# A change to a kernel

A Trainium2 kernel in Tile for eight cores. Each change is traced through the code before it is run; then its result is given, and at the end why.

## The kernel

This version passes the check below. Lines that stand in the diff are not repeated here, as marked.

~~~python
import concourse.bass as bass
# ... lines 2 to 7 stand in the diff
ALU = mybir.AluOpType
AX = mybir.AxisListType
NB = 8
P = 128
# ... lines 12 to 17 stand in the diff
def kernel(tc, ins, outs):
    nc = tc.nc
    x, ctx = ins["x"], ins["ctx_1024"]
    out = outs[0]
    from contextlib import ExitStack
    with ExitStack() as es:
        es.enter_context(nc.allow_low_precision("bf16 operands"))
        es.enter_context(nc.allow_non_contiguous_dma("weight layouts"))
        cst = es.enter_context(tc.tile_pool(name="cst", bufs=1))
# ... lines 27 to 34 stand in the diff
        wkk = cst.tile([P, 2, 16, 16], BF, name="wkk")
        wv = cst.tile([P, 2, 16, 16], BF, name="wv")
        woT = cst.tile([P, 2, E], BF, name="woT")
        w1T = cst.tile([P, 2, HID], BF, name="w1T")
        w2T = cst.tile([P, 2, HID], BF, name="w2T")
        h1T = cst.tile([P, 8, HID], BF, name="h1T")
# ... lines 41 to 262 stand in the diff
                cc.wait_inc(cc.sems[b], inc, acquire=[every[:, b]])
        for b in range(NB):
            nc.sync.dma_start(out=ov[b], in_=every[:, b])
~~~

## The check

Each version is built for the chip and then run in the instruction-level simulator with its race detector on. The run must end, and the outputs must be finite and agree with the reference within bounds. A version can fail by a data race, a semaphore race, a deadlock, NaN or inf, wrong values, a read of memory that it has not written, or a refusal by the build. The simulator fills memory that was never written with NaN and refuses most reads of bytes that still belong to an earlier tile. Tile gives a tile its slot at its first write; tiles of one tag take their slots in the order in which the code first writes them, while other ready work may be reordered; a deadlock over slots is found when the kernel is built.

## Change 1, to the kernel above

~~~diff
--- before.py
+++ after.py
@@ -2,6 +2,7 @@
 import concourse.tile as tile
 from concourse import mybir
 from concourse.masks import make_identity
+import numpy as np
 BF = mybir.dt.bfloat16
 F32 = mybir.dt.float32
 ACT = mybir.ActivationFunctionType
@@ -12,6 +13,89 @@
 E = 256
 HID = 1024
 G = 2
+N = G * P
+NG = NB // G
+class Plan:
+    LAT = 0.18
+    def __init__(self):
+        self.ops, self.writers, self.users, self.ready = [], {}, {}, {}
+        self.bufs, self.tag_of = {}, {}
+    def tile(self, key, tag, bufs):
+        self.tag_of[key] = tag
+        self.bufs[tag] = bufs
+    def op(self, engs, due, reads, writes, table=None, lag=None, after=()):
+        i = len(self.ops)
+        deps = {}
+        for k in reads:
+            if k in self.ready:
+                deps[("t", k)] = self.ready[k]
+            for w in self.writers.get(k, ()):
+                deps[w] = max(deps.get(w, -9.0), -(lag or {}).get(k, 0.0))
+            self.users.setdefault(k, []).append(i)
+        for w in after:
+            deps[w] = max(deps.get(w, -9.0), 0.0)
+        for k in writes:
+            self.writers.setdefault(k, []).append(i)
+            self.users.setdefault(k, []).append(i)
+        alloc = [k for k in writes if k in self.tag_of and len(self.writers[k]) == 1]
+        self.ops.append(dict(engs=engs, due=due, deps=deps, table=table, alloc=alloc, i=i))
+        return i
+    def run(self):
+        n = len(self.ops)
+        free, table = {}, [None]
+        fin, eng_of, left, order = {}, {}, set(range(n)), []
+        seq = {}
+        def start(o):
+            t = 0.0
+            for d, lag in o["deps"].items():
+                if isinstance(d, tuple):
+                    t = max(t, lag)
+                    continue
+                if d not in fin:
+                    return None
+                t = max(t, fin[d] + lag, 0.0)
+            for k in o["alloc"]:
+                tag = self.tag_of[k]
+                s = seq.setdefault(tag, [])
+                if len(s) >= self.bufs[tag]:
+                    for u in self.users[s[-self.bufs[tag]]]:
+                        if u not in fin:
+                            return None
+                        t = max(t, fin[u] + self.LAT)
+            return t
+        while left:
+            best = None
+            cand = {}
+            for i in left:
+                o = self.ops[i]
+                t = start(o)
+                if t is None:
+                    continue
+                for e, (cost, _) in o["engs"].items():
+                    lat = 0.0
+                    for d in o["deps"]:
+                        if not isinstance(d, tuple) and d in eng_of and eng_of[d] != e:
+                            lat = self.LAT
+                    sw = o["table"] is not None and table[0] is not None and o["table"] != table[0]
+                    cand.setdefault(e, []).append((max(t + lat, free.get(e, 0.0)), o["due"] + (8.0 if sw else 0.0), i, cost + (1.3 if sw else 0.0)))
+            for e, cs in cand.items():
+                t0 = min(c[0] for c in cs)
+                c = min((c for c in cs if c[0] <= t0 + 0.12), key=lambda c: (c[1], c[2]))
+                if best is None or (c[0], c[1]) < best[0]:
+                    best = ((c[0], c[1]), e, c)
+            assert best is not None, "no piece can go next"
+            _, e, (t, _, i, cost) = best
+            o = self.ops[i]
+            if o["table"] is not None:
+                table[0] = o["table"]
+            for k in o["alloc"]:
+                seq.setdefault(self.tag_of[k], []).append(k)
+            fin[i] = t + cost
+            free[e] = t + cost
+            eng_of[i] = e
+            left.discard(i)
+            order.append((t, len(order), e, i))
+        return order, fin
 def input_shard_spec():
     s = (("core_a", "core_b", "hbm"), None, None)
     return {"x": s, "ctx_1024": s}
@@ -27,8 +111,7 @@
         wk = es.enter_context(tc.tile_pool(name="wk", bufs=2))
         fb = es.enter_context(tc.tile_pool(name="fb", bufs=2))
         psS = es.enter_context(tc.tile_pool(name="psS", bufs=1, space=bass.MemoryType.PSUM))
-        psF = es.enter_context(tc.tile_pool(name="psF", bufs=2, space=bass.MemoryType.PSUM))
-        psM = es.enter_context(tc.tile_pool(name="psM", bufs=2, space=bass.MemoryType.PSUM))
+        psA = es.enter_context(tc.tile_pool(name="psA", bufs=4, space=bass.MemoryType.PSUM))
         xs = cst.tile([P, NB, E], BF, name="xs")
         ctxT = cst.tile([P, 2, NB * P], BF, name="ctxT")
         wq = cst.tile([P, 2, 16, 16], BF, name="wq")
@@ -41,222 +124,333 @@
         h2T = cst.tile([P, 8, HID], BF, name="h2T")
         w3T = cst.tile([P, 8, E], BF, name="w3T")
         ctxf = ctx.rearrange("b s e -> (b s) e")
-        nc.scalar.dma_start(out=xs[:, 0, :], in_=x[0])
-        nc.sync.dma_start_transpose(out=ctxT[:, :, 0:P], in_=ctxf[0:P, :])
-        for c in range(2):
-            nc.scalar.dma_start(out=wq[:, c], in_=ins["L0_xattn_Wq"][:, c * P:(c + 1) * P, :].rearrange("h p d -> p h d"))
-            nc.gpsimd.dma_start(out=wkk[:, c], in_=ins["L0_xattn_Wk"][:, c * P:(c + 1) * P, :].rearrange("h p d -> p h d"))
-        for c in range(2):
-            nc.scalar.dma_start(out=wv[:, c], in_=ins["L0_xattn_Wv"][:, c * P:(c + 1) * P, :].rearrange("h p d -> p h d"))
-        nc.scalar.dma_start(out=xs[:, 1:NB, :], in_=x[1:NB].rearrange("b s e -> s b e"))
-        nc.sync.dma_start_transpose(out=woT[:, :, :], in_=ins["L0_xattn_Wo"][:, :])
-        nc.sync.dma_start_transpose(out=ctxT[:, :, P:2 * P], in_=ctxf[P:2 * P, :])
-        nc.sync.dma_start_transpose(out=w1T[:, :, :], in_=ins["L0_ffn_w1_w"][:, :])
-        nc.sync.dma_start_transpose(out=w2T[:, :, :], in_=ins["L0_ffn_w2_w"][:, :])
-        nc.sync.dma_start_transpose(out=ctxT[:, :, 2 * P:], in_=ctxf[2 * P:, :])
-        for c in range(4):
-            nc.sync.dma_start_transpose(out=h1T[:, :, c * 256:(c + 1) * 256], in_=ins["L0_ffn_h1_w"][c * 256:(c + 1) * 256, :])
-        for c in range(4):
-            nc.sync.dma_start_transpose(out=h2T[:, :, c * 256:(c + 1) * 256], in_=ins["L0_ffn_h2_w"][c * 256:(c + 1) * 256, :])
-        nc.sync.dma_start_transpose(out=w3T[:, :, :], in_=ins["L0_ffn_w3_w"][:, :])
-        ident = cst.tile([P, P], BF, name="ident")
-        make_identity(nc, ident[:])
-        ones_c = cst.tile([P, 16], BF, name="ones_c")
-        nc.gpsimd.memset(ones_c[:], 1.0)
-        parm = cst.tile([P, 2], F32, name="parm")
-        nc.gpsimd.memset(parm[:, 0:1], 1.0)
-        nc.gpsimd.memset(parm[:, 1:2], 0.0)
-        for i in range(1, 8):
-            for par in range(2):
-                nc.gpsimd.affine_select(out=parm[:, par:par + 1], in_=parm[:, par:par + 1], compare_op=ALU.is_gt,
-                                        fill=float((i % 2) == par), base=16 * i, pattern=[[0, 1]], channel_multiplier=-1)
-        onehot = cst.tile([P, 4, P], BF, name="onehot")
-        nc.gpsimd.memset(onehot[:], 0.0)
-        for r in range(4):
-            nc.gpsimd.affine_select(out=onehot[:], in_=onehot[:], compare_op=ALU.not_equal, fill=-1.0,
-                                    base=-36 * r, pattern=[[-1, 4], [0, P]], channel_multiplier=1)
-        negh = cst.tile([P, NB], F32, name="negh")
-        nc.gpsimd.memset(negh[:], -0.5)
-        vaug, mrep = [], []
-        for i in range(2):
-            v = cst.tile([P, 16, 17], BF, name=f"vaug{i}")
-            nc.gpsimd.memset(v[:, :, 16:17], 1.0)
-            vaug.append(v)
-            m = cst.tile([P, 4, 32], BF, name=f"mrep{i}")
-            nc.gpsimd.memset(m[:], 0.0)
-            mrep.append(m)
-        sraw = cst.tile([32, P], BF, name="sraw")
-        for i, n in enumerate(("w1", "w2", "h1", "h2")):
-            nc.gpsimd.dma_start(out=sraw[8 * i:8 * i + 8, :], in_=ins[f"L0_ffn_{n}_s"].rearrange("(t p) -> t p", p=P))
-        scl = cst.tile([P, 32], F32, name="scl")
-        ps = psM.tile([P, 32], BF, name="ps_scl", tag="m")
-        nc.tensor.transpose(ps[:], sraw[:], ident[0:32, 0:32])
-        nc.vector.tensor_copy(scl[:], ps[:])
+        rows = np.arange(P)
+        tab = np.zeros((P, 8), np.float32)
+        tab[:, 0] = (rows // 16) % 2 == 0
+        tab[:, 1] = (rows // 16) % 2 == 1
+        for k in range(4):
+            tab[:, 2 + k] = -1.0 * (rows % 32 == 4 * (rows // 32) + k)
+        tabd = nc.inline_tensor(tab)
+        tabs = cst.tile([P, 8], F32, name="tabs")
         def bcast(ap, n):
             return ap.rearrange("(o n) -> o n", o=1).broadcast_to([P, n])
         gx = cst.tile([P, 1], BF, name="gx")
         gf = cst.tile([P, 1], BF, name="gf")
         bo_b = cst.tile([P, E], BF, name="bo_b")
         s3_b = cst.tile([P, E], BF, name="s3_b")
-        nc.gpsimd.dma_start(out=gx[:], in_=bcast(ins["g_xattn"], 1))
-        nc.gpsimd.dma_start(out=gf[:], in_=bcast(ins["g_ffn"], 1))
-        nc.gpsimd.dma_start(out=bo_b[:], in_=bcast(ins["L0_xattn_bo"], E))
-        nc.gpsimd.dma_start(out=s3_b[:], in_=bcast(ins["L0_ffn_w3_s"], E))
+        sraw = cst.tile([32, P], BF, name="sraw")
+        nc.sync.dma_start(out=xs[:, 0, :], in_=x[0])
+        nc.scalar.dma_start(out=xs[:, 1, :], in_=x[1])
+        nc.sync.dma_start(out=tabs[:], in_=tabd[:, :])
+        for c in range(2):
+            nc.scalar.dma_start(out=wq[:, c], in_=ins["L0_xattn_Wq"][:, c * P:(c + 1) * P, :].rearrange("h p d -> p h d"))
+        nc.sync.dma_start_transpose(out=ctxT[:, :, 0:2 * P], in_=ctxf[0:2 * P, :])
+        for c in range(2):
+            nc.scalar.dma_start(out=wkk[:, c], in_=ins["L0_xattn_Wk"][:, c * P:(c + 1) * P, :].rearrange("h p d -> p h d"))
+        nc.sync.dma_start(out=gx[:], in_=bcast(ins["g_xattn"], 1))
+        for c in range(2):
+            nc.sync.dma_start(out=wv[:, c], in_=ins["L0_xattn_Wv"][:, c * P:(c + 1) * P, :].rearrange("h p d -> p h d"))
+        nc.sync.dma_start(out=bo_b[:], in_=bcast(ins["L0_xattn_bo"], E))
+        nc.sync.dma_start(out=xs[:, 2:4, :], in_=x[2:4].rearrange("b s e -> s b e"))
+        nc.sync.dma_start_transpose(out=ctxT[:, :, 2 * P:4 * P], in_=ctxf[2 * P:4 * P, :])
+        nc.sync.dma_start_transpose(out=woT[:, :, :], in_=ins["L0_xattn_Wo"][:, :])
+        for i, n in enumerate(("w1", "w2", "h1", "h2")):
+            nc.sync.dma_start(out=sraw[8 * i:8 * i + 8, :], in_=ins[f"L0_ffn_{n}_s"].rearrange("(t p) -> t p", p=P))
+        nc.sync.dma_start_transpose(out=w1T[:, :, :], in_=ins["L0_ffn_w1_w"][:, :])
+        nc.sync.dma_start_transpose(out=w2T[:, :, :], in_=ins["L0_ffn_w2_w"][:, :])
+        for c in range(4):
+            nc.sync.dma_start_transpose(out=h1T[:, :, c * 256:(c + 1) * 256], in_=ins["L0_ffn_h1_w"][c * 256:(c + 1) * 256, :])
+        for c in range(4):
+            nc.sync.dma_start_transpose(out=h2T[:, :, c * 256:(c + 1) * 256], in_=ins["L0_ffn_h2_w"][c * 256:(c + 1) * 256, :])
+        nc.sync.dma_start_transpose(out=w3T[:, :, :], in_=ins["L0_ffn_w3_w"][:, :])
+        nc.sync.dma_start_transpose(out=ctxT[:, :, 4 * P:], in_=ctxf[4 * P:, :])
+        nc.sync.dma_start(out=xs[:, 4:NB, :], in_=x[4:NB].rearrange("b s e -> s b e"))
+        nc.sync.dma_start(out=gf[:], in_=bcast(ins["g_ffn"], 1))
+        nc.sync.dma_start(out=s3_b[:], in_=bcast(ins["L0_ffn_w3_s"], E))
+        negt = cst.tile([P, 1], F32, name="negt")
+        nc.gpsimd.memset(negt[:], -0.5)
+        ident = cst.tile([P, P], BF, name="ident")
+        make_identity(nc, ident[:])
+        cmask = cst.tile([P, P], BF, name="cmask")
+        nc.gpsimd.memset(cmask[:], 0.0)
+        nc.gpsimd.affine_select(out=cmask[:], in_=cmask[:], compare_op=ALU.is_ge, fill=-1e30, base=0,
+                                pattern=[[-1, P]], channel_multiplier=1)
+        pmask = cst.tile([P, P], BF, name="pmask")
+        nc.gpsimd.memset(pmask[:], 3e38)
+        nc.gpsimd.affine_select(out=pmask[:], in_=pmask[:], compare_op=ALU.is_ge, fill=0.0, base=0,
+                                pattern=[[1, P]], channel_multiplier=-1)
+        parm = tabs[:, 0:2]
+        negh = negt[:, 0:1]
+        onehot = cst.tile([P, 4, P], BF, name="onehot")
+        vaug = cst.tile([P, NB, 16, 17], BF, name="vaug")
+        mrep = [cst.tile([P, 4, 32], BF, name=f"mrep{i}") for i in range(2)]
+        nc.vector.memset(vaug[:, :, :, 16:17], 1.0)
+        for m in mrep:
+            nc.vector.memset(m[:], 0.0)
+        scl = cst.tile([P, 32], F32, name="scl")
+        sgl = cst.tile([P, 16], F32, name="sgl")
         tgx = cst.tile([P, 1], F32, name="tgx")
         tgf = cst.tile([P, 1], F32, name="tgf")
-        nc.scalar.activation(out=tgx[:], in_=gx[:], func=ACT.Tanh)
-        nc.scalar.activation(out=tgf[:], in_=gf[:], func=ACT.Tanh)
         bog = cst.tile([P, E], F32, name="bog")
         s3g = cst.tile([P, E], F32, name="s3g")
-        nc.gpsimd.tensor_scalar(bog[:], bo_b[:], tgx[:], None, ALU.mult)
-        nc.gpsimd.tensor_scalar(s3g[:], s3_b[:], tgf[:], None, ALU.mult)
         x2s = cst.tile([P, NB, E], F32, name="x2s")
         mine = cst.tile([P, NB, E], BF, name="mine")
-        def layernorm(src, dst):
-            st = wk.tile([P, 6], F32, name="st")
-            mv = wk.tile([P, 2], F32, name="mv")
-            ve = wk.tile([P, 1], F32, name="ve")
-            rs = wk.tile([P, 1], F32, name="rs")
-            nc.vector.bn_stats(st[:], src)
-            nc.vector.bn_aggr(mv[:], st[:])
-            nc.vector.tensor_scalar(ve[:], mv[:, 1:2], 1e-5, None, ALU.add)
-            nc.gpsimd.tensor_tensor(rs[:], ve[:], negh[:, 0:1], ALU.pow)
-            nc.vector.tensor_scalar(dst, src, mv[:, 0:1], rs[:], ALU.subtract, ALU.mult)
-        xn2T = {}
-        def attention(b):
-            xn = wk.tile([P, E], BF, name="xn")
-            layernorm(xs[:, b, :], xn[:])
-            pt = psM.tile([P, 2, P], BF, name="pt", tag="m")
-            for c in range(2):
-                nc.tensor.transpose(pt[:, c, :], xn[:, c * P:(c + 1) * P], ident[:])
-            xnT = wk.tile([P, 2, P], BF, name="xnT")
-            nc.vector.tensor_copy(xnT[:], pt[:])
+        every = cst.tile([P, NB, 8, E], BF, name="every")
+        pl = Plan()
+        T = {}
+        PE, AC, DV, PO = "PE", "ACT", "DVE", "POOL"
+        def tile(key, pool, shape, dt, tag, bufs):
+            pl.tile(key, tag, bufs)
+            kw = {} if pool is psA or pool is psS else {"bufs": bufs}
+            def get():
+                if key not in T:
+                    T[key] = pool.tile(shape, dt, name=tag, tag=tag, **kw)
+                return T[key]
+            return get
+        def psum(key, shape, dt=F32):
+            return tile(key, psA, shape, dt, "a", 4)
+        pl.ready.update(x0=2.6, x1=2.8, tabs=2.9, wq=5.55, wk=7.4, wv=9.2, bo=9.4, x2=9.8, x3=9.8, sraw=11.3, wo=10.7, gx=6.5, gf=36.5,
+                        x4=36.4, x5=36.4, x6=36.4, x7=36.4, w1=13.6, w2=15.7, w3=34.4, s3=36.6,
+                        **{f"ctx{b}": (5.0, 5.0, 10.3, 10.3, 35.5, 35.5, 35.5, 35.5)[b] for b in range(NB)},
+                        **{f"h{l}c{c}": 17.8 + 2.07 * (c + 4 * (l - 1)) for l in (1, 2) for c in range(4)})
+        T0, TP, SL = 26.0, 26.0, 1.3
+        gelus = {}
+        def consts():
+            pl.op({DV: (0.34, lambda: nc.vector.tensor_copy(onehot[:], tabs[:, 2:6].rearrange("p (k o) -> p k o", o=1).broadcast_to([P, 4, P])))},
+                  6.0, ["tabs"], ["onehot"])
+            pl.op({AC: (0.1, lambda: nc.scalar.activation(out=tgx[:], in_=gx[:], func=ACT.Tanh))}, 9.0, ["gx"], ["tgx"])
+            pl.op({PO: (0.9, lambda: nc.gpsimd.tensor_scalar(bog[:], bo_b[:], tgx[:], None, ALU.mult))}, 14.0, ["tgx", "bo"], ["bog"])
+            pl.op({AC: (0.1, lambda: nc.scalar.activation(out=tgf[:], in_=gf[:], func=ACT.Tanh))}, 36.0, ["gf"], ["tgf"])
+            pl.op({PO: (0.9, lambda: nc.gpsimd.tensor_scalar(s3g[:], s3_b[:], tgf[:], None, ALU.mult))}, 37.0, ["tgf", "s3"], ["s3g"])
+            ps = psum("ps_scl", [P, 32], BF)
+            pl.op({PE: (0.1, lambda: nc.tensor.transpose(ps()[:], sraw[:], ident[0:32, 0:32]))}, 15.0, ["sraw"], ["ps_scl"])
+            def f():
+                nc.vector.tensor_copy(scl[:], ps()[:])
+                nc.vector.tensor_scalar(sgl[:, 0:8], scl[:, 0:8], 0.5, None, ALU.mult)
+                nc.vector.tensor_tensor(sgl[:, 8:16], sgl[:, 0:8], scl[:, 8:16], ALU.mult)
+            pl.op({DV: (0.3, f)}, 15.0, ["ps_scl"], ["scl"])
+        def ln(key, src, srckey, dst, due):
+            mv = tile(("mv", key), wk, [P, 2], F32, "mv", 6)
+            ve = tile(("ve", key), wk, [P, 1], F32, "ve", 4)
+            rs = tile(("rs", key), wk, [P, 1], F32, "rs", 6)
+            def stats():
+                st = wk.tile([P, 6], F32, name="st", bufs=4)
+                nc.vector.bn_stats(st[:], src)
+                nc.vector.bn_aggr(mv()[:], st[:])
+                nc.vector.tensor_scalar(ve()[:], mv()[:, 1:2], 1e-5, None, ALU.add)
+            pl.op({DV: (0.55, stats)}, due, [srckey], [("mv", key), ("ve", key)])
+            pl.op({PO: (0.51, lambda: nc.gpsimd.tensor_tensor(rs()[:], ve()[:], negh, ALU.pow))}, due + 0.8, [("ve", key)], [("rs", key)])
+            pl.op({DV: (0.26, lambda: nc.vector.tensor_scalar(dst[0]()[:], src, mv()[:, 0:1], rs()[:], ALU.subtract, ALU.mult))}, due + 1.5,
+                  [srckey, ("mv", key), ("rs", key)], [dst[1]])
+        def transposes(key, src, srckey, dst, dstkey, due):
+            pt = psum(("pt", key), [P, 2, P], BF)
+            def f():
+                for c in range(2):
+                    nc.tensor.transpose(pt()[:, c, :], src()[:, c * P:(c + 1) * P], ident[:])
+            pl.op({PE: (0.25, f)}, due, [srckey], [("pt", key)])
+            pl.op({DV: (0.20, lambda: nc.vector.tensor_copy(dst(), pt()[:])),
+                   AC: (0.26, lambda: nc.scalar.activation(out=dst(), in_=pt()[:], func=ACT.Copy))}, due + 0.4, [("pt", key)], [dstkey])
+        def attention(b, d0, window):
             bs = slice(b * P, (b + 1) * P)
-            pq = psM.tile([P, 4, P], F32, name="pq", tag="m")
-            for hf in range(2):
+            K = lambda *a: (a[0], b, *a[1:])
+            xn = tile(K("xn"), wk, [P, E], BF, "xn", 3)
+            ln(("a", b), xs[:, b, :], f"x{b}", (xn, K("xn")), d0)
+            xnT = tile(K("xnT"), wk, [P, 2, P], BF, "xnT", 3)
+            transposes(("x", b), lambda: xn(), K("xn"), lambda: xnT()[:], K("xnT"), d0 + 2)
+            pq = psum(K("pq"), [P, 2, P])
+            pk = psum(K("pk"), [P, 2, P])
+            pv = psum(K("pv"), [P, E])
+            qT = tile(K("qT"), wk, [P, 2, P], BF, "qT", 6)
+            kz = tile(K("kz"), wk, [P, 2, 2, P], BF, "kz", 6)
+            def f():
+                for hf in range(2):
+                    for c in range(2):
+                        nc.tensor.matmul(pq()[:, hf, :], wq[:, c, 8 * hf:8 * hf + 8, :].rearrange("p h d -> p (h d)"), xnT()[:, c, :], start=c == 0, stop=c == 1)
+            pl.op({PE: (0.35, f)}, d0 + 3, [K("xnT"), "wq"], [K("pq")])
+            pl.op({AC: (0.27, lambda: nc.scalar.activation(out=qT()[:], in_=pq()[:], func=ACT.Copy)),
+                   DV: (0.34, lambda: nc.vector.tensor_copy(qT()[:], pq()[:]))}, d0 + 3.5, [K("pq")], [K("qT")])
+            def f():
+                for hf in range(2):
+                    for c in range(2):
+                        nc.tensor.matmul(pk()[:, hf, :], wkk[:, c, 8 * hf:8 * hf + 8, :].rearrange("p h d -> p (h d)"), ctxT[:, c, bs], start=c == 0, stop=c == 1)
+            pl.op({PE: (0.35, f)}, d0 + 2.5, [f"ctx{b}", "wk"], [K("pk")])
+            for i in range(2):
+                pl.op({DV: (0.39, lambda i=i: nc.vector.tensor_scalar(kz()[:, :, i, :], pk()[:], parm[:, i:i + 1], None, ALU.mult)),
+                       AC: (0.36, lambda i=i: nc.scalar.activation(out=kz()[:, :, i, :], in_=pk()[:], func=ACT.Copy, scale=parm[:, i:i + 1]))}, d0 + 3.3, [K("pk"), "tabs"], [K("kz")])
+            def f():
                 for c in range(2):
-                    nc.tensor.matmul(pq[:, hf, :], wq[:, c, 8 * hf:8 * hf + 8, :].rearrange("p h d -> p (h d)"), xnT[:, c, :], start=c == 0, stop=c == 1)
-            for hf in range(2):
+                    nc.tensor.matmul(pv()[:], ctxT[:, c, bs], wv[:, c].rearrange("p h d -> p (h d)"), start=c == 0, stop=c == 1)
+            pl.op({PE: (0.30, f)}, d0 + 7, [f"ctx{b}", "wv"], [K("pv")])
+            pl.op({AC: (0.27, lambda: nc.scalar.activation(out=vaug[:, b, :, 0:16], in_=pv()[:].rearrange("p (h d) -> p h d", d=16), func=ACT.Copy)),
+                   DV: (0.34, lambda: nc.vector.tensor_copy(vaug[:, b, :, 0:16], pv()[:].rearrange("p (h d) -> p h d", d=16)))}, d0 + 7.5, [K("pv")], [K("va")])
+            s1 = [tile(K("s1", r), psS, [P, 4, P], F32, f"sc{r}", 1) for r in range(4)]
+            sS = tile(K("sS"), wk, [P, 4, 4, P], BF, "sS", 3)
+            tr = tile(K("tr"), wk, [P, 4, 4, 64], BF, "tr", 3)
+            def f():
+                for hf in range(2):
+                    for r in range(4):
+                        rr = slice(32 * r, 32 * r + 32)
+                        nc.tensor.matmul(s1[r]()[:, 2 * hf:2 * hf + 2, :], qT()[rr, hf, :], kz()[rr, hf, :, :], start=True, stop=True)
+            pl.op({PE: (0.5, f)}, d0 + 5, [K("qT"), K("kz")], [K("s1", r) for r in range(4)])
+            pick = {}
+            for r in range(4):
+                def act(r=r):
+                    pick[r] = 1
+                    nc.scalar.activation(out=sS()[:, r], in_=s1[r]()[:], func=ACT.Copy)
+                def dve(r=r):
+                    nc.vector.tensor_tensor(sS()[:, r], s1[r]()[:], cmask[:].rearrange("p (o t) -> p o t", o=1).broadcast_to([P, 4, P]), ALU.add)
+                def mask(r=r):
+                    nc.gpsimd.affine_select(out=sS()[:, r], in_=sS()[:, r], compare_op=ALU.is_ge, fill=-1e30, base=0,
+                                            pattern=[[0, 4], [-1, P]], channel_multiplier=1)
+                if r in DVE_R:
+                    pl.op({DV: (0.6, dve)}, d0 + 5.6, [K("s1", r)], [K("sS", r)] if r else [K("sS", r), K("sS")])
+                else:
+                    pl.op({AC: (0.48, act)}, d0 + 5.6, [K("s1", r)], [K("s1c", r)] if r else [K("s1c", r), K("sS")])
+                    pl.op({PO: (0.58, mask)}, d0 + 6.2, [K("s1c", r)], [K("sS", r)])
+            for r0 in (1, 0):
+                pl.op({DV: (0.34, lambda r0=r0: nc.vector.tensor_tensor(tr()[:, r0::2], sS()[:, r0::2, :, 0:64], sS()[:, r0::2, :, 64:128], ALU.max))},
+                      d0 + 7, [K("sS"), K("sS", r0), K("sS", r0 + 2)], [K("tr")])
+            mr = mrep[b % 2]
+            def f():
+                tf = tr()[:].rearrange("p r k t -> p (r k) t")
+                for w in (32, 16, 8, 4, 2):
+                    nc.vector.tensor_tensor(tf[:, :, 0:w], tf[:, :, 0:w], tf[:, :, w:2 * w], ALU.max)
+                nc.vector.tensor_tensor(mr[:, :, 0:16],
+                                        tf[:, :, 0].rearrange("p (o h) -> p o h", o=1).broadcast_to([P, 4, 16]),
+                                        tf[:, :, 1].rearrange("p (o h) -> p o h", o=1).broadcast_to([P, 4, 16]), ALU.max)
+            pl.tile(K("mr"), f"mr{b % 2}", 1)
+            pl.op({DV: (1.1, f)}, d0 + 7.6, [K("tr")], [K("mr")])
+            pm = psum(K("pm"), [P, P], BF)
+            mT = tile(K("mT"), wk, [P, P], BF, "mT", 4)
+            pl.op({PE: (0.18, lambda: nc.tensor.transpose(pm()[:], mr[:].rearrange("p a b -> p (a b)"), ident[:]))}, d0 + 8.7, [K("mr")], [K("pm")])
+            pl.op({DV: (0.13, lambda: nc.vector.tensor_copy(mT()[:], pm()[:])),
+                   AC: (0.16, lambda: nc.scalar.activation(out=mT()[:], in_=pm()[:], func=ACT.Copy))}, d0 + 9, [K("pm")], [K("mT")])
+            s2 = [tile(K("s2", r), psS, [P, 4, P], F32, f"sc{r}", 1) for r in range(4)]
+            pT = tile(K("pT"), wk, [P, 4, 4, P], BF, "pT", 3)
+            def f():
+                for k in range(4):
+                    hf, par = k // 2, k % 2
+                    for r in range(4):
+                        rr = slice(32 * r, 32 * r + 32)
+                        nc.tensor.matmul(s2[r]()[:, k, :], kz()[rr, hf, par, :], qT()[rr, hf, :], start=True, stop=False)
+                    for r in range(4):
+                        rr = slice(32 * r, 32 * r + 32)
+                        nc.tensor.matmul(s2[r]()[:, k, :], onehot[rr, k, :], mT()[rr, :], start=False, stop=True)
+            pl.op({PE: (0.8, f)}, d0 + 10, [K("kz"), K("qT"), K("mT"), "onehot"], [K("s2", r) for r in range(4)], after=window[0])
+            exps = []
+            for r in range(4):
+                exps.append(pl.op({AC: (0.48, lambda r=r: nc.scalar.activation(out=pT()[:, r], in_=s2[r]()[:], func=ACT.Exp, scale=0.25))},
+                                  d0 + 11, [K("s2", r)], [K("pe", r)] if r else [K("pe", r), K("pT")], table="exp", after=window[1]))
+                pl.op({PO: (0.58, lambda r=r: nc.gpsimd.affine_select(out=pT()[:, r], in_=pT()[:, r], compare_op=ALU.is_ge, fill=0.0, base=0,
+                                                                      pattern=[[0, 4], [1, P]], channel_multiplier=-1)),
+                       DV: (0.34, lambda r=r: nc.vector.tensor_tensor(pT()[:, r], pT()[:, r], pmask[:].rearrange("p (o t) -> p o t", o=1).broadcast_to([P, 4, P]), ALU.min))},
+                      d0 + 11.6, [K("pe", r), K("pT")], [K("pm", r)])
+            po = psum(K("po"), [P, 16, 17])
+            on = tile(K("on"), wk, [P, 16, 16], BF, "on", 3)
+            def f():
+                for r in range(4):
+                    for k in range(4):
+                        h = 8 * (k // 2) + 2 * r + k % 2
+                        nc.tensor.matmul(po()[:, h, :], pT()[:, r, k, :], vaug[:, b, h, :], start=True, stop=True)
+            pl.op({PE: (0.5, f)}, d0 + 14, [K("va"), K("pT")] + [K("pm", r) for r in range(4)], [K("po")], lag={K("pm", 3): 0.3, K("pm", 2): 0.2})
+            def f():
+                rc = wk.tile([P, 16], F32, name="rc")
+                nc.vector.reciprocal(rc[:], po()[:, :, 16])
+                nc.vector.tensor_tensor(on()[:], po()[:, :, 0:16], rc[:].rearrange("p (h o) -> p h o", o=1).broadcast_to([P, 16, 16]), ALU.mult)
+            pl.op({DV: (0.65, f)}, d0 + 14.7, [K("po")], [K("on")])
+            oT = tile(K("oT"), wk, [P, 2, P], BF, "oT", 3)
+            transposes(("o", b), lambda: on()[:].rearrange("p h d -> p (h d)"), K("on"), lambda: oT()[:], K("oT"), d0 + 15.5)
+            xb = tile(K("xb"), wk, [P, E], F32, "xb", 3)
+            pl.op({PO: (0.65, lambda: nc.gpsimd.tensor_tensor(xb()[:], xs[:, b, :], bog[:], ALU.add))}, d0 + 13, ["bog", f"x{b}"], [K("xb")])
+            py = psum(K("py"), [P, E])
+            def f():
                 for c in range(2):
-                    nc.tensor.matmul(pq[:, 2 + hf, :], wkk[:, c, 8 * hf:8 * hf + 8, :].rearrange("p h d -> p (h d)"), ctxT[:, c, bs], start=c == 0, stop=c == 1)
-            qT = wk.tile([P, 2, P], BF, name="qT")
-            nc.vector.tensor_copy(qT[:], pq[:, 0:2, :])
-            kz = wk.tile([P, 2, 2, P], BF, name="kz")
-            nc.vector.tensor_scalar(kz[:, :, 0, :], pq[:, 2:4, :], parm[:, 0:1], None, ALU.mult)
-            nc.scalar.activation(out=kz[:, :, 1, :], in_=pq[:, 2:4, :], func=ACT.Copy, scale=parm[:, 1:2])
-            pv = psM.tile([P, E], F32, name="pv", tag="m")
-            for c in range(2):
-                nc.tensor.matmul(pv[:], ctxT[:, c, bs], wv[:, c].rearrange("p h d -> p (h d)"), start=c == 0, stop=c == 1)
-            va = vaug[b % 2]
-            nc.scalar.activation(out=va[:, :, 0:16], in_=pv[:].rearrange("p (h d) -> p h d", d=16), func=ACT.Copy)
-            sS = wk.tile([P, 4, 4, P], BF, name="sS")
-            s1 = [psS.tile([P, 4, P], F32, name=f"s1_{r}", tag=f"sc{r}") for r in range(4)]
-            for hf in range(2):
-                for r in range(4):
-                    rr = slice(32 * r, 32 * r + 32)
-                    nc.tensor.matmul(s1[r][:, 2 * hf:2 * hf + 2, :], qT[rr, hf, :], kz[rr, hf, :, :], start=True, stop=True)
-            for r in range(4):
-                nc.scalar.activation(out=sS[:, r], in_=s1[r][:], func=ACT.Copy)
-                nc.gpsimd.affine_select(out=sS[:, r], in_=sS[:, r], compare_op=ALU.is_ge, fill=-1e30, base=0,
-                                        pattern=[[0, 4], [-1, P]], channel_multiplier=1)
-            sv = sS[:].rearrange("p r k t -> p (r k) t")
-            tr = wk.tile([P, 16, 64], BF, name="tr")
-            nc.vector.tensor_tensor(tr[:], sv[:, :, 0:64], sv[:, :, 64:128], ALU.max)
-            for w in (32, 16, 8, 4, 2):
-                nc.vector.tensor_tensor(tr[:, :, 0:w], tr[:, :, 0:w], tr[:, :, w:2 * w], ALU.max)
-            mr = mrep[b % 2]
-            nc.vector.tensor_tensor(mr[:, :, 0:16],
-                                    tr[:, :, 0].rearrange("p (o h) -> p o h", o=1).broadcast_to([P, 4, 16]),
-                                    tr[:, :, 1].rearrange("p (o h) -> p o h", o=1).broadcast_to([P, 4, 16]), ALU.max)
-            pm = psM.tile([P, P], BF, name="pm", tag="m")
-            nc.tensor.transpose(pm[:], mr[:].rearrange("p a b -> p (a b)"), ident[:])
-            mT = wk.tile([P, P], BF, name="mT")
-            nc.vector.tensor_copy(mT[:], pm[:])
-            pT = wk.tile([P, 4, 4, P], BF, name="pT")
-            s2 = [psS.tile([P, 4, P], F32, name=f"s2_{r}", tag=f"sc{r}") for r in range(4)]
-            for k in range(4):
-                hf, par = k // 2, k % 2
-                for r in range(4):
-                    rr = slice(32 * r, 32 * r + 32)
-                    nc.tensor.matmul(s2[r][:, k, :], kz[rr, hf, par, :], qT[rr, hf, :], start=True, stop=False)
-                for r in range(4):
-                    rr = slice(32 * r, 32 * r + 32)
-                    nc.tensor.matmul(s2[r][:, k, :], onehot[rr, k, :], mT[rr, :], start=False, stop=True)
-            for r in range(4):
-                nc.scalar.activation(out=pT[:, r], in_=s2[r][:], func=ACT.Exp, scale=0.25)
-                nc.gpsimd.affine_select(out=pT[:, r], in_=pT[:, r], compare_op=ALU.is_ge, fill=0.0, base=0,
-                                        pattern=[[0, 4], [1, P]], channel_multiplier=-1)
-            po = psM.tile([P, 16, 17], F32, name="po", tag="m")
-            for r in range(4):
-                for k in range(4):
-                    h = 8 * (k // 2) + 2 * r + k % 2
-                    nc.tensor.matmul(po[:, h, :], pT[:, r, k, :], va[:, h, :], start=True, stop=True)
-            rc = wk.tile([P, 16], F32, name="rc")
-            nc.vector.reciprocal(rc[:], po[:, :, 16])
-            on = wk.tile([P, 16, 16], BF, name="on")
-            nc.vector.tensor_tensor(on[:], po[:, :, 0:16], rc[:].rearrange("p (h o) -> p h o", o=1).broadcast_to([P, 16, 16]), ALU.mult)
-            onf = on[:].rearrange("p h d -> p (h d)")
-            pt2 = psM.tile([P, 2, P], BF, name="pt2", tag="m")
-            for c in range(2):
-                nc.tensor.transpose(pt2[:, c, :], onf[:, c * P:(c + 1) * P], ident[:])
-            oT = wk.tile([P, 2, P], BF, name="oT")
-            nc.vector.tensor_copy(oT[:], pt2[:])
-            py = psM.tile([P, E], F32, name="py", tag="m")
-            for c in range(2):
-                nc.tensor.matmul(py[:], oT[:, c, :], woT[:, c, :], start=c == 0, stop=c == 1)
-            xb = wk.tile([P, E], F32, name="xb")
-            nc.gpsimd.tensor_tensor(xb[:], xs[:, b, :], bog[:], ALU.add)
-            nc.vector.scalar_tensor_tensor(x2s[:, b, :], py[:], tgx[:], xb[:], ALU.mult, ALU.add)
-            xn2 = wk.tile([P, E], BF, name="xn2")
-            layernorm(x2s[:, b, :], xn2[:])
-            pt3 = psM.tile([P, 2, P], BF, name="pt3", tag="m")
-            for c in range(2):
-                nc.tensor.transpose(pt3[:, c, :], xn2[:, c * P:(c + 1) * P], ident[:])
-            g = b // G
-            if g not in xn2T:
-                xn2T[g] = fb.tile([P, 2, G * P], BF, name="xn2T")
-            j = b % G
-            nc.vector.tensor_copy(xn2T[g][:, :, j * P:(j + 1) * P], pt3[:])
-        N = G * P
-        def ffn(g):
-            xt = xn2T[g]
-            ga = fb.tile([P, 8, N], BF, name="ga")
+                    nc.tensor.matmul(py()[:], oT()[:, c, :], woT[:, c, :], start=c == 0, stop=c == 1)
+            pl.op({PE: (0.3, f)}, d0 + 16.5, [K("oT"), "wo"], [K("py")])
+            pl.op({DV: (0.36, lambda: nc.vector.scalar_tensor_tensor(x2s[:, b, :], py()[:], tgx[:], xb()[:], ALU.mult, ALU.add))}, d0 + 17,
+                  [K("py"), K("xb"), "tgx"], [K("x2")])
+            xn2 = tile(K("xn2"), wk, [P, E], BF, "xn2", 3)
+            ln(("f", b), x2s[:, b, :], K("x2"), (xn2, K("xn2")), d0 + 17.5)
+            g, j = b // G, b % G
+            transposes(("f", b), lambda: xn2(), K("xn2"), lambda: xn2T[:, g, :, j * P:(j + 1) * P], ("xn2T", g), d0 + 20)
+            return exps
+        xn2T = cst.tile([P, NG, 2, N], BF, name="xn2T")
+        sends = {}
+        def ffn_first(g, due):
+            ga = tile(("h", g, 1), fb, [P, 8, N], BF, "hh1", 2)
             for t in range(8):
-                pf = psF.tile([P, 2, N], F32, name="pf", tag="f")
+                pf = psum(("f1", g, t), [P, 2, N])
+                th = tile(("th", g, t), wk, [P, N], F32, "th", 3)
+                u1 = tile(("u1", g, t), wk, [P, N], F32, "u1", 3)
                 ts = slice(t * P, (t + 1) * P)
-                for i, w in enumerate((w1T, w2T)):
-                    for c in range(2):
-                        nc.tensor.matmul(pf[:, i, :], w[:, c, ts], xt[:, c, :], start=c == 0, stop=c == 1)
-                sl = wk.tile([P, N], F32, name="sl")
-                nc.scalar.activation(out=sl[:], in_=pf[:, 0, :], func=ACT.Silu, scale=scl[:, t:t + 1])
-                nc.vector.scalar_tensor_tensor(ga[:, t, :], pf[:, 1, :], scl[:, 8 + t:9 + t], sl[:], ALU.mult, ALU.mult)
-            cur = ga
-            for li, w in enumerate((h1T, h2T)):
-                nx = fb.tile([P, 8, N], BF, name=f"hh{li}")
+                def f(pf=pf, ts=ts):
+                    for i, w in enumerate((w1T, w2T)):
+                        for c in range(2):
+                            nc.tensor.matmul(pf()[:, i, :], w[:, c, ts], xn2T[:, g, c, :], start=c == 0, stop=c == 1)
+                d = due(t)
+                pl.op({PE: (0.55, f)}, d, [("xn2T", g), "w1", "w2"], [("f1", g, t)])
+                pl.op({AC: (0.36, lambda pf=pf, th=th, t=t: nc.scalar.activation(out=th()[:], in_=pf()[:, 0, :], func=ACT.Tanh, scale=sgl[:, t:t + 1]))},
+                      d, [("f1", g, t), "scl"], [("th", g, t)])
+                pl.op({DV: (0.36, lambda pf=pf, th=th, u1=u1: nc.vector.scalar_tensor_tensor(u1()[:], th()[:], 1.0, pf()[:, 0, :], ALU.add, ALU.mult))},
+                      d, [("th", g, t), ("f1", g, t)], [("u1", g, t)])
+                pl.op({DV: (0.42, lambda pf=pf, u1=u1, t=t: nc.vector.scalar_tensor_tensor(ga()[:, t, :], pf()[:, 1, :], sgl[:, 8 + t:9 + t], u1()[:], ALU.mult, ALU.mult))},
+                      d, [("u1", g, t), ("f1", g, t)], [("h", g, 1, t)] + ([("h", g, 1)] if t == 0 else []))
+        def ffn_rest(g, due, before2, before3):
+            get = {1: tile(("h", g, 1), fb, [P, 8, N], BF, "hh1", 2)}
+            for li in (2, 3):
+                get[li] = tile(("h", g, li), fb, [P, 8, N], BF, f"hh{li}", 2)
+                w = (h1T, h2T)[li - 2]
                 for t in range(8):
+                    pf = psum(("fh", g, li, t), [P, N])
                     ts = slice(t * P, (t + 1) * P)
-                    pf = psF.tile([P, N], F32, name="pf2", tag="f")
-                    for c in range(8):
-                        nc.tensor.matmul(pf[:], w[:, c, ts], cur[:, c, :], start=c == 0, stop=c == 7)
-                    s0 = 16 + 8 * li + t
-                    nc.scalar.activation(out=nx[:, t, :], in_=pf[:], func=ACT.Gelu, scale=scl[:, s0:s0 + 1])
-                cur = nx
+                    def f(pf=pf, ts=ts, cur=get[li - 1], w=w):
+                        for c in range(8):
+                            nc.tensor.matmul(pf()[:], w[:, c, ts], cur()[:, c, :], start=c == 0, stop=c == 7)
+                    d = due(8 * (li - 2) + t)
+                    pl.op({PE: (1.07, f)}, d, [("h", g, li - 1, c) for c in range(8)] + [("h", g, li - 1), f"h{li - 1}c{t // 2}"], [("fh", g, li, t)],
+                          lag={("h", g, li - 1, c): 0.13 * c for c in range(8)})
+                    s0 = 8 * li + t
+                    gelus[g, li, t] = pl.op({AC: (0.36, lambda pf=pf, nx=get[li], t=t, s0=s0: nc.scalar.activation(out=nx()[:, t, :], in_=pf()[:], func=ACT.Gelu, scale=scl[:, s0:s0 + 1]))},
+                                            d, [("fh", g, li, t), "scl"], [("h", g, li, t)] + ([("h", g, li)] if t == 0 else []),
+                                            table="gelu", after=(before2, before3)[li - 2])
             for j in range(G):
                 b = g * G + j
-                pf = psF.tile([P, E], F32, name="pf3", tag="f")
-                for c in range(8):
-                    nc.tensor.matmul(pf[:], cur[:, c, j * P:(j + 1) * P], w3T[:, c, :], start=c == 0, stop=c == 7)
-                yt = wk.tile([P, E], F32, name="yt")
-                nc.vector.tensor_tensor(yt[:], pf[:], s3g[:], ALU.mult)
-                nc.gpsimd.tensor_tensor(mine[:, b, :], yt[:], x2s[:, b, :], ALU.add)
-        for b in range(2 * G):
-            attention(b)
-        for g in range(NB // G):
-            ffn(g)
-            for b in range((g + 2) * G, min((g + 3) * G, NB)):
-                attention(b)
-        every = cst.tile([P, NB, 8, E], BF, name="every")
+                pf = psum(("f3", g, j), [P, E])
+                yt = tile(("yt", b), wk, [P, E], F32, "yt", 3)
+                def f(pf=pf, j=j, cur=get[3]):
+                    for c in range(8):
+                        nc.tensor.matmul(pf()[:], cur()[:, c, j * P:(j + 1) * P], w3T[:, c, :], start=c == 0, stop=c == 7)
+                d = due(16 + j)
+                pl.op({PE: (1.2, f)}, d, [("h", g, 3, c) for c in range(8)] + [("h", g, 3), "w3"], [("f3", g, j)],
+                      lag={("h", g, 3, c): 0.13 * c for c in range(8)})
+                pl.op({DV: (0.36, lambda pf=pf, yt=yt: nc.vector.tensor_tensor(yt()[:], pf()[:], s3g[:], ALU.mult))}, d, [("f3", g, j), "s3g"], [("yt", b)])
+                def f(yt=yt, b=b):
+                    sends[b] = nc.gpsimd.tensor_tensor(mine[:, b, :], yt()[:], x2s[:, b, :], ALU.add)
+                pl.op({PO: (0.7, f)}, d, [("yt", b), ("x2", b)], [("mine", b)])
+        DVE_R = (3,)
+        consts()
+        ex = {n: [] for n in range(NG + 1)}
+        def block_attention(n, d0, window):
+            for j in range(G):
+                ex[n] += attention(n * G + j, d0 + 3 * j, window)
+        start = lambda g: T0 + TP * g
+        block_attention(0, 0.0, ((), ()))
+        block_attention(1, 14.0, ((), ()))
+        def first(g):
+            ffn_first(g, (lambda t: 23.0 + 0.4 * t) if g == 0 else (lambda t: start(g) - 12 + SL * t))
+        first(0)
+        first(1)
+        for g in range(NG):
+            ffn_rest(g, lambda s, g=g: start(g) + SL * s, ex[g + 1] if g + 1 < NG else (), ())
+            if g + 2 < NG:
+                block_attention(g + 2, start(g + 1) - 16.0, ([gelus[g, 3, 4]], [gelus[g, 3, 7]]))
+                first(g + 2)
+        order, fin = pl.run()
+        with tc.manual_schedule(engines={mybir.EngineType.PE, mybir.EngineType.Activation, mybir.EngineType.DVE, mybir.EngineType.Pool}):
+            for _, _, e, i in order:
+                pl.ops[i]["engs"][e][1]()
         ov = out.rearrange("(r b) s e -> b s r e", b=NB)
+        tc.hold_ready_signals([list(range(8))], behind=sends[1].ins)
         with tc.collective(replica_groups=[list(range(8))], shared_outs=[every[:]], sems=NB) as cc:
             for b in range(NB):
                 inc = cc.remote_dma_broadcast_einops(every[:, b], mine[:, b], remote_sem=cc.sems[b], repeat="R p f -> S p R f")
~~~

### Trace

**Step 1. Hunks.**
- Imports: numpy is added.
- `Plan`: a Python list scheduler; it touches no device memory.
- Pools: `psF` and `psM` (2 bufs each) become `psA`, 4 bufs, tag `"a"`.
- - Loads: the gpsimd DMAs move to sync or scalar, and `tabs` comes from `nc.inline_tensor`.
- Constants: `cmask`, `pmask`, `negt`, `sgl`, a per-batch `vaug`, and `every` moved up.
- Attention and ffn become deferred closures; Silu becomes Tanh plus two vector operations.
- Emission happens under `tc.manual_schedule`, followed by `tc.hold_ready_signals`.

**Step 2. PSUM space.** `psS` has tags `sc0` to `sc3`, one buffer each, of [P,4,128] fp32 = 2048 bytes: 4 banks. `psA` has 4 slots. Its largest tile is `pf` [P,2,256] fp32 = 2048 bytes, and `po` is 16*17*4 = 1088. The total is 8 banks, which exactly fills PSUM.

**Step 3. SBUF space.** In `cst`, inputs and weights take 57,344 bytes, `every` 32,768, `x2s` 8,192, `mine` 4,096, `xn2T` 4,096, `vaug` 4,352, and the rest about 6,000: near 116,900. `fb` holds three tags x 2 x 4,096 = 24,576. `wk` holds `sS` 12,288, `pT` 12,288, `tr` 6,144, `kz` 6,144, `th`/`u1`/`yt` 9,216, and others about 15,000: near 61,000. The sum is about 202,500 against about 212,800. The margin is about 10 KB.

**Step 4. Loads and dtypes.** Does a moved DMA now cast on a hardware queue, where the Trainium skill's DMA page allows no cast? `x` and `Wq` already went to BF tiles on scalar without a cast, and transposes require 2-byte data. `gx`, `bo_b` and `sraw` previously used gpsimd, so their source dtype is not proved by print; a uniform bf16 input set is the natural reading. `tabs` is F32 from a float32 array. All DMA transposes are on sync, so there is a single transposing stream.

**Step 5. Tables.** The old `onehot` put -1 at p = 36r + k. The new rule `rows % 32 == 4 * (rows // 32) + k` gives p = 32r + 4r + k, which is identical. `parm` columns are even and odd 16-row blocks, as wanted by `kz`. `negh = negt[:, 0:1]` is written by memset before use.

**Step 6. Masks.** `cmask` keeps 0 where p - t >= 0 and else holds -1e30; adding it to row scores matches the affine_select for r = 3. `pmask` is 3e38 where t >= p and else 0; min with nonnegative exponentials keeps or zeroes. 3e38 is finite in bf16. The add has only one PSUM input.

**Step 7. Silu.** `sgl[:,0:8]` = s1/2 and `sgl[:,8:16]` = s1*s2/2. Then `u1 = (th + 1) * pf0` and `ga = pf1 * sgl * u1` = s1 pf0 (1 + tanh(s1 pf0/2))/2 * s2 pf1, which equals silu times the second branch. Each vector operation has one PSUM tensor.

**Step 8. Accumulation groups.** `pq` runs hf=0 c=0 (start), c=1 (stop), then hf=1. The first group is finished before the second start clears the bank's bits, and its data stays. `s2[r]` runs k=0 start, then the onehot add, then k=1. The four row tiles write four different banks, so the row-tile collision the Trainium skill's PSUM page describes does not arise. `po` has 16 single-matmul groups.

**Step 9. Closures.** Is a loop variable captured late? `lambda i=i`, `r=r`, `r0=r0`, `pf=pf, th=th, t=t`, `cur=get[li - 1], w=w` bind at definition. Each `f` is passed to `pl.op` before the name is rebound. `xn2T` and `start` exist before the first call. `K("pm")` = ("pm", b) and `K("pm", r)` = ("pm", b, r) differ, and "x2" the string differs from ("x2", b).

**Step 10. Ordering.** Can a consumer be emitted before its producer? `start` returns None if any dependency is missing from `fin`. A negative lag changes only time, not that test. So `order` is topological over the listed keys. Example: `tr` r0=1 reads sS 1 and 3, r0=0 reads 0 and 2, and both write `K("tr")`, which the fold reads. The group's `xn2T` has two writers, both before `f1`. Tile supplies the semaphores on real accesses.

**Step 11. Slots and partial first writes.** `alloc` is set only on the first-listed writer: `K("sS")` on r=0, ("h",g,1) on t=0. Can a sibling write first while the slot is held? For `hh1`, g=2 needs `xn2T` of batches 4 and 5, whose `s2` waits on `gelus[0, 3, 4]`; that needs all layer-2 tiles of group 0, hence all readers of its `hh1`. g=3 repeats this through `gelus[1, 3, 4]`. For `sS` (3 bufs), s1(3) must first obtain the single `sc` buffers, and tr(0), with due 7 against 22, is far earlier. `hh3` for g=2 comes a whole group period after the group-0 `f3`. The `sS` and `hh3` cases hold by priority rather than by construction, but with wide distance.

**Step 12. Tag `"a"` against the gelu gate.** `fh(0,2,t)` takes an `"a"` slot; its gelu waits for `ex[1]`, the exps of batches 2 and 3, which need `pm`, also in tag `"a"`. If four `fh` were placed before pm(3), no piece could go and the assert would fire. Dues: mr(3) = 24.6 and pm(3) = 25.7; `f1(0,t)` = 23 to 25.8; `fh` = 26 upward, after all eight `ga`. Batches 2 and 3 have data by 10.3, so their first halves run early. For g=1, pm(5) has due 47.7, ga(1,7) 49.1 and fh(1,2,0) 52. Inputs arrive at 36.4, and PE is occupied by `fh(0,*)` with due 26 to 47. The order holds on these figures though contention makes g=1 narrower. Later groups have inputs long present.

**Step 13. Engine cycles.** Since emission is one topological list, and each listed allocation demands the earlier tile's users already emitted (`if u not in fin: return None`), in-order queues cannot wait on a later instruction of the list at those allocations; the partial first writes of step 11 are outside this test. `st` and `rc` live inside a single DVE closure.

**Step 14. Operand shapes.** `tr()[:, r0::2]` is [P,2,4,64], three free dims with unmergeable steps; the tensor_tensor form takes 3-D patterns besides the partitions, so it fits. `vaug[:, b, :, 0:16]` has two.

**Step 15. Collective.** `sends[1]` is set when the closure runs, before `hold_ready_signals(..., behind=sends[1].ins)`. That pool instruction depends on nothing remote, so all eight cores reach it. `every` is written only by the collective and read after `acquire`. The helper's own rules are not printed.

**Step 16. Weighing.** No certain fault was met. The riskiest place is the shared `"a"` tag against the gelu gate of step 12, where the dues together with a PE still occupied by `fh(0,*)` likely close it: fh(1,2,0) at 52 after pm(5) at 47.7. The riskiest new access is `ga` of group 2 into `hh1`, closed by `after=window[0]`. The forecast is a pass, with a scheduling stall as the main alternative.

Verdict before the run: it passes the check (chance of passing: 70 in 100).

### Result

The version passed the check.

## Why change 1 passed

A near version read memory that it had not written, or went out of bounds:

~~~text
concourse.bass_interp.WorkerFailure: Worker process crashed during simulation: 1 (exit code 1), 2 (exit code 1), 3 (exit code 1), 4 (exit code 1), 5 (exit code 1), 6 (exit code 1), 7 (exit code 1), 8 (exit code 1)
Worker 1 raised RuntimeError: Attempt to read data for sbuf tensor hh1_1745 (id: 226) accessed memory that's potentially conflicting with
- hh1_736 (line 208, id: 110)
(The other workers' errors are in this exception's `raised`, and on stderr.)
~~~

From that version to this one:

~~~diff
--- before.py
+++ after.py
@@ -96,5 +96,4 @@
             left.discard(i)
             order.append((t, len(order), e, i))
-        order.sort()
         return order, fin
 def input_shard_spec():
~~~

The rule comes from the printed code and the message: emission order decides what each read sees. `for _, _, e, i in order:` issues closures in list order, so a reader ahead of its writer gets no dependency on it.

The break comes from the negative `lag`: with a lag of 0 a consumer's `t` is never before its producer's finish. A layer-2 `fh` depends on `("h", g, 1, 7)` with 0.13 * 7 = 0.91, while the `ga` piece costs 0.42. With `LAT` 0.18 added, `fh` may be given a start 0.91 - 0.18 = 0.73 before that piece ends, 0.31 before it starts. Chunks 5 and 6 allow the same, by 0.05 and 0.18.

`run` still picks `fh` only after `if d not in fin: return None` is satisfied, and `order.append((t, len(order), e, i))` records picking order. That list is topological although its `t` values are not.

The near version differs only by `order.sort()`, which put `t` first. A matmul could then be issued before the `ga` writes it needs. `hh1` has two slots, so its bytes still belonged to an older tile: "Attempt to read data for sbuf tensor hh1_1745" conflicting with `hh1_736`. The chunk is likely 7; the message names only the tiles.

On a chip. No chip run of this version is shown, and a pass in the simulator leaves that open.

The trace in hindsight. Step 10 decided it: a negative lag changes time, while the `fin` test keeps the picking order topological; it did not say that the loop follows that order rather than `t`. Step 12 is false in "`fh(0,*)` with due 26 to 47": the last is 26 + 1.3 * 15 = 45.5. Step 14 is false in "three free dims with unmergeable steps" for `tr()[:, r0::2]`: its k step 64 and unit t merge into 256; only the `sS` slices keep three. The run settles the doubts of steps 4, 11, 12 and 15 in the simulator: load dtypes, partial first writes, the shared tag `"a"` and the collective's helper. Step 4's dtypes were a guess, and step 15 rested on unprinted helper rules.

To carry over. When a host-side scheduler lets a consumer's modelled start precede its producer's finish, check that instructions are emitted in dependency order and not sorted by modelled start time.
